# Embedding gathers, pairwise feature dot products and a three-layer MLP tower

A Trainium2 kernel in raw Bass, and a series of changes to it. Each change is traced through the code, then its result is given.

The kernel handles 2048 samples as 16 chunks of 128, with five hand-synchronised engine programs. The GPSIMD queue gathers 27 embedding rows per sample into 18 slots, and PE transposes them in groups of up to four through the PSUM bank `xt`. ACT and DVE then write a high and a low part into `xs`, so that PE can multiply them by equally split weights into `acc`. For each chunk PE also forms Gram blocks in `gram`, from which ACT and DVE build the pairwise products that complete the first layer; the second layer's transposes and sums share the bank `misc`, and DVE reduces the third layer into `y`. Counting semaphores order every hand-over, and the interactions and upper layers of every chunk but the last are interleaved with the first layer of later chunks.

## The inputs

The reference program's inputs, by name, type and shape:

~~~text
dense_ctx: float32 [2048, 16]
ids: int32 [2048, 27]
tbl_0: float32 [1000, 128]
tbl_1: float32 [125000, 128]
tbl_2: float32 [1000, 128]
tbl_3: float32 [1250, 128]
tbl_4: float32 [12500, 128]
tbl_5: float32 [1250, 128]
tbl_6: float32 [12500, 128]
tbl_7: float32 [1250, 128]
tbl_8: float32 [1250, 128]
tbl_9: float32 [1250, 128]
tbl_10: float32 [12500, 128]
tbl_11: float32 [1000, 128]
tbl_12: float32 [1000, 128]
tbl_13: float32 [1000, 128]
tbl_14: float32 [1250, 128]
tbl_15: float32 [12500, 128]
tbl_16: float32 [1250, 128]
tbl_17: float32 [1000, 128]
tbl_18: float32 [12500, 128]
tbl_19: float32 [1000, 128]
tbl_20: float32 [1000, 128]
tbl_21: float32 [12500, 128]
tbl_22: float32 [1250, 128]
tbl_23: float32 [1250, 128]
tbl_24: float32 [1000, 128]
tbl_25: float32 [1000, 128]
tbl_26: float32 [1000, 128]
W_top1: float32 [3823, 512]
b_top1: float32 [512]
W_top2: float32 [512, 256]
b_top2: float32 [256]
W_top3: float32 [256, 1]
~~~

## The kernel

This version passes the check below.

~~~python
from contextlib import ExitStack
import numpy as np
import concourse.bass as bass
from concourse import mybir
F32 = mybir.dt.float32
F32R = mybir.dt.float32r
ALU = mybir.AluOpType
ACT = mybir.ActivationFunctionType
P = 128
NF = 27
BATCH, DENSE, H1, H2 = 2048, 16, 512, 256
NC = BATCH // P
NPAIR = NF * (NF - 1) // 2
SHIFTS = NPAIR // NF
TAIL = NPAIR + DENSE + 1
KT = -(-TAIL // P)
KLAST = TAIL - (KT - 1) * P
NK = NF + KT
NT = NK + H2 * (H1 // P) // H1
GROUP = 4
NG = -(-NF // GROUP)
FP = 32
Q = P // FP
QUADS = P // (Q * Q)
SLOTS = 18
AHEAD = 6
STAGE = 4
def features(g):
    return range(g * GROUP, min((g + 1) * GROUP, NF))
def mlp_tower(nc, t, out):
    ids = t["ids"].rearrange("(c p) f -> c p f", p=P)
    dense = t["dense_ctx"].rearrange("(c t j) d -> c j t d", t=FP, j=Q)
    with ExitStack() as ctx:
        def sb(name, shape, dt=F32):
            return ctx.enter_context(nc.sbuf_tensor(name, shape, dt))
        def psum(name, shape):
            return ctx.enter_context(nc.psum_tensor(name, shape, F32))
        def sem(name):
            return ctx.enter_context(nc.semaphore(name))
        w1h = sb("w1_high", [P, NK, H1], F32R)
        w1l = sb("w1_low", [P, NK, H1], F32R)
        xs = [sb(f"x_split{i}", [P, 2, P, FP], F32R) for i in range(2)]
        rows = sb("rows", [P, SLOTS, P])
        AW = (NF + SHIFTS) * NF
        arena = sb("arena", [P, max(AW + NF * FP, STAGE * H1)])
        w_stage = arena[:, 0:STAGE * H1].rearrange("p (s n) -> p s n", s=STAGE)
        d_feat = arena[:, 0:NF * FP].rearrange("p (g t) -> p g t", t=FP)
        full = arena[:, 0:AW].rearrange("p (g f) -> p g f", f=NF)
        d_samp = arena[:, AW:AW + NF * FP].rearrange("p (g f) -> p g f", f=FP)
        h1 = arena[:, AW:AW + H1]
        h2 = arena[:, AW:AW + H2]
        packed = sb("packed", [P, KT * P])
        th = sb("turned_high", [P, H1 // P, P], F32R)
        tl = sb("turned_low", [P, H1 // P, P], F32R)
        w2h = sb("w2_high", [P, H1 // P, H2], F32R)
        w2l = sb("w2_low", [P, H1 // P, H2], F32R)
        b2 = sb("b2", [P, H2])
        w3 = sb("w3", [P, H2])
        ident = sb("ident", [P, P])
        idx = [sb(f"idx{i}", [P, NF], t["ids"].dtype) for i in range(2)]
        y = sb("y", [P, NC])
        yt = arena[0:NC, AW:AW + P]
        acc = [psum(f"acc{i}", [P, H1]) for i in range(2)]
        xt = psum("x_turned_bank", [P, GROUP, P])
        gram = [psum(f"gram{i}", [P, Q, 2, P]) for i in range(2)]
        misc = psum("misc", [P, H1])
        misc_turn = misc[:, :].rearrange("p (k b) -> p k b", b=P)
        gathered = [sem(f"gathered{s}") for s in range(SLOTS)]
        idx_in = [sem(f"idx_in{i}") for i in range(2)]
        w_in = [sem(f"w_in{s}") for s in range(STAGE)]
        w_high, w_low = sem("w_high"), sem("w_low")
        ident_in, consts_in, cleared = sem("ident_in"), sem("consts_in"), sem("cleared")
        dense_in, slots_freed = sem("dense_in"), sem("slots_freed")
        x_turned, x_high, x_low = sem("x_turned"), sem("x_high"), sem("x_low")
        gram_done, gram_read = sem("gram_done"), sem("gram_read")
        gram_half = sem("gram_half")
        d_turned, full_done, pack_done = sem("d_turned"), sem("full_done"), sem("pack_done")
        pair_turned, pair_high, pair_low = sem("pair_turned"), sem("pair_high"), sem("pair_low")
        acc_done, h1_done = sem("acc_done"), sem("h1_done")
        h1_turned, h1t_high, h1t_low = sem("h1_turned"), sem("h1t_high"), sem("h1t_low")
        fc2_done, h2_done, y_done = sem("fc2_done"), sem("h2_done"), sem("y_done")
        y_turned, y_copied, stored = sem("y_turned"), sem("y_copied"), sem("stored")
        CONSTS = 2 * 16
        def tile_rows(k):
            return KLAST if k == NK - 1 else P
        def weights_before(g):
            return range((g - 1) * GROUP + AHEAD if g else 0, min(g * GROUP + AHEAD, NT))
        def split_tile(k):
            n = tile_rows(k)
            if k < NK:
                return w1h[0:n, k, :], w1l[0:n, k, :]
            ks = slice((k - NK) * (H1 // H2), (k - NK + 1) * (H1 // H2))
            return [w[:, ks, :].rearrange("p k n -> p (k n)") for w in (w2h, w2l)]
        def slot_of(par, f):
            n = par * NF + f
            return n % SLOTS, n // SLOTS
        USES = 2 * NF // SLOTS
        block = ctx.enter_context(nc.Block())
        @block.sync
        def _(sp):
            def load_ids(m, par, c):
                sp.dma_start(idx[par][:, :], ids[c]).then_inc(idx_in[par], 16)
            def load_dense(c):
                for j in range(Q):
                    sp.dma_start(packed[FP * j:FP * j + FP, NPAIR:NPAIR + DENSE],
                                 dense[c, j]).then_inc(dense_in, 16)
            load_ids(0, 0, 0)
            sp.dma_start(ident[:, :], t["ident"]).then_inc(ident_in, 16)
            load_ids(0, 1, 1)
            w2_tiles = t["W_top2"].rearrange("(t k p) n -> t p k n", p=P, k=H1 // H2)
            for k in range(NT):
                n, stage, a = tile_rows(k), w_stage[:, k % STAGE], (k - NF) * P
                if k >= STAGE:
                    sp.wait_ge(w_low, k - STAGE + 1)
                if k < NF:
                    sp.dma_start(stage, t["w1"][k * P:(k + 1) * P]).then_inc(w_in[k % STAGE], 16)
                elif k < NK:
                    sp.dma_start(stage[0:n], t["w1_tail"][a:a + n]).then_inc(w_in[k % STAGE], 16)
                else:
                    sp.dma_start(stage.rearrange("p (k n) -> p k n", n=H2), w2_tiles[k - NK]).then_inc(w_in[k % STAGE], 16)
            sp.dma_start(b2[:, :], t["b_top2"].to_broadcast([P, H2])).then_inc(consts_in, 16)
            sp.dma_start(w3[:, :], t["W_top3"].to_broadcast([P, H2])).then_inc(consts_in, 16)
            sp.wait_ge(cleared, 1)
            load_dense(0)
            def chunk(m, par, last=False):
                c = 2 * m + par
                if not last:
                    sp.wait_ge(x_turned, (c + 1) * NF)
                    load_ids(m, par, c + 2)
                if not (last and par == 1):
                    sp.wait_ge(pair_turned, c + 1)
                    load_dense(c + 1)
            with sp.Fori(0, NC // 2 - 1) as m:
                for par in range(2):
                    chunk(m, par)
            for par in range(2):
                chunk(NC // 2 - 1, par, last=True)
            sp.wait_ge(y_copied, 1)
            sp.dma_start(out.rearrange("(c p) o -> c (p o)", p=P), yt).then_inc(stored, 16)
            sp.wait_ge(stored, 16)
        @block.gpsimd
        def _(pool):
            def gathers(m, par, first=False):
                pool.wait_ge(idx_in[par], 16 * (m + 1))
                for f in range(NF):
                    slot, _ = slot_of(par, f)
                    n = par * NF + f - SLOTS
                    if n >= 0 or not first:
                        pool.wait_ge(x_turned, m * (2 * NF) + n + 1)
                    if not first:
                        pool.sem_inc(slots_freed, 1)
                    nc.gpsimd.indirect_dma_start(
                        rows[:, slot, :], None, t[f"tbl_{f}"],
                        bass.IndirectOffsetOnAxis(ap=idx[par][:, f:f + 1], axis=0),
                    ).then_inc(gathered[slot], 16)
            for par in range(2):
                gathers(0, par, first=True)
            with pool.Fori(1, NC // 2) as m:
                for par in range(2):
                    gathers(m, par)
        @block.tensor
        def _(pe):
            def turn(m, par, f):
                slot, use = slot_of(par, f)
                pe.wait_ge(gathered[slot], (m * USES + use + 1) * 16)
                if f % GROUP == 0 and not (isinstance(m, int) and m == 0 and par == 0 and f == 0):
                    pe.wait_ge(x_low, (m * 2 + par) * NG + f // GROUP)
                nc.tensor.transpose(xt[:, f % GROUP, :], rows[:, slot, :], ident[:, :]).then_inc(x_turned, 1)
            def turn_group(m, par, g):
                for f in features(g):
                    turn(m, par, f)
            def fc1(m, par, fs, first=False):
                for f in fs:
                    if f == 0 and not first:
                        pe.wait_ge(h1_done, m * 2 + par - 1)
                    if f % GROUP == 0:
                        pe.wait_ge(x_low, (m * 2 + par) * NG + f // GROUP + 1)
                    if first and par == 0:
                        pe.wait_ge(w_low, f + 1)
                    xh, xl = xs[par][:, 0, :, f], xs[par][:, 1, :, f]
                    nc.tensor.matmul(acc[par][:, :], xh, w1h[:, f, :], start=f == 0, stop=False)
                    nc.tensor.matmul(acc[par][:, :], xh, w1l[:, f, :], start=False, stop=False)
                    nc.tensor.matmul(acc[par][:, :], xl, w1h[:, f, :], start=False, stop=False)
            def grams(m, par, q):
                if isinstance(m, int) and m == 0 and par == 0 and q < 2:
                    pe.wait_ge(cleared, 1)
                else:
                    pe.wait_ge(gram_read, (m * 2 + par) * QUADS + q - 1)
                for i in range(Q):
                    s = (q * Q + i) * Q
                    mm = nc.tensor.matmul(gram[q % 2][:, i, :, :], xs[par][:, 0, s:s + Q, :],
                                          xs[par][:, :, s:s + Q, :], start=True, stop=True)
                mm.then_inc(gram_done, 1)
            def turn_pairs(m, par, c):
                pe.wait_ge(pack_done, c + 1)
                pe.wait_ge(dense_in, (c + 1) * (Q * 16))
                if not (isinstance(c, int) and c == 0):
                    pe.wait_ge(h2_done, c)
                for k in range(KT):
                    tr = nc.tensor.transpose(misc_turn[:, k, :], packed[:, k * P:(k + 1) * P], ident[:, :])
                tr.then_inc(pair_turned, 1)
            def fc1_pairs(m, par, c):
                pe.wait_ge(pair_high, c + 1)
                if isinstance(c, int) and c == 0:
                    pe.wait_ge(w_low, NK)
                size = [P] * (KT - 1) + [KLAST]
                for k, n in enumerate(size):
                    nc.tensor.matmul(acc[par][:, :], th[0:n, k, :], w1h[0:n, NF + k, :], start=False, stop=False)
                    nc.tensor.matmul(acc[par][:, :], th[0:n, k, :], w1l[0:n, NF + k, :], start=False, stop=False)
                pe.wait_ge(pair_low, c + 1)
                for k, n in enumerate(size):
                    mm = nc.tensor.matmul(acc[par][:, :], tl[0:n, k, :], w1h[0:n, NF + k, :],
                                          start=False, stop=k == KT - 1)
                mm.then_inc(acc_done, 1)
            def turn_h1(c):
                pe.wait_ge(h1_done, c + 1)
                for k in range(H1 // P):
                    tr = nc.tensor.transpose(misc_turn[:, k, :], h1[:, k * P:(k + 1) * P], ident[:, :])
                tr.then_inc(h1_turned, 1)
            def fc2(c):
                pe.wait_ge(h1t_low, c + 1)
                if isinstance(c, int) and c == 0:
                    pe.wait_ge(w_low, NT)
                for k in range(H1 // P):
                    nc.tensor.matmul(misc[:, 0:H2], th[:, k, :], w2h[:, k, :], start=k == 0, stop=False)
                    nc.tensor.matmul(misc[:, 0:H2], th[:, k, :], w2l[:, k, :], start=False, stop=False)
                for k in range(H1 // P):
                    mm = nc.tensor.matmul(misc[:, 0:H2], tl[:, k, :], w2h[:, k, :], start=False, stop=k == H1 // P - 1)
                mm.then_inc(fc2_done, 1)
            def before(m, par):
                return (m, 0) if par else (m - 1, 1)
            def chunk(m, par, first=False, last=False):
                c = 2 * m + par
                pm, pp = before(m, par)
                for g in range(NG):
                    fs = features(g)
                    turn_group(*((m, par, g + 1) if g + 1 < NG else (m, 1, 0) if par == 0 else (m + 1, 0, 0)))
                    if g == 0 and not first:
                        turn_h1(c - 2)
                    if g < QUADS // 2:
                        grams(pm, pp, 2 * g)
                    fc1(m, par, fs[:1] if g == 6 else fs[:2], first)
                    if g == 6:
                        fc1_pairs(pm, pp, c - 1)
                    if g < QUADS // 2:
                        grams(pm, pp, 2 * g + 1)
                    if g == 1 and not first:
                        fc2(c - 2)
                    fc1(m, par, fs[1:] if g == 6 else fs[2:], first)
                    if g == 5:
                        turn_pairs(pm, pp, c - 1)
            def first_chunk():
                turn_group(0, 0, 0)
                for g in range(NG):
                    fs, ahead = list(features(g)), list(features(g + 1)) if g + 1 < NG else []
                    for f in ahead[:2]:
                        turn(0, 0, f)
                    fc1(0, 0, fs[:1], first=True)
                    for f in ahead[2:]:
                        turn(0, 0, f)
                    fc1(0, 0, fs[1:], first=True)
                turn_group(0, 1, 0)
            def last_chunk():
                m, c = NC // 2 - 1, NC - 1
                turn_group(m, 1, 1)
                turn_h1(c - 2)
                for q in range(QUADS):
                    grams(m, 0, q)
                    fc1(m, 1, [q])
                    if q in (1, 3, 5):
                        turn_group(m, 1, (q + 3) // 2)
                    if q == 4:
                        fc2(c - 2)
                fc1(m, 1, [8])
                turn_group(m, 1, 5)
                fc1(m, 1, [9, 10])
                turn_group(m, 1, 6)
                fc1(m, 1, [11, 12, 13])
                turn_pairs(m, 0, c - 1)
                fc1(m, 1, [14, 15])
                fc1_pairs(m, 0, c - 1)
                grams(m, 1, 0)
                fc1(m, 1, [16])
                grams(m, 1, 1)
                turn_h1(c - 1)
                grams(m, 1, 2)
                fc1(m, 1, [17])
                grams(m, 1, 3)
                fc1(m, 1, [18])
                grams(m, 1, 4)
                fc2(c - 1)
                grams(m, 1, 5)
                fc1(m, 1, [19])
                grams(m, 1, 6)
                fc1(m, 1, [20])
                grams(m, 1, 7)
                fc1(m, 1, range(21, NF))
                turn_pairs(m, 1, c)
                fc1_pairs(m, 1, c)
                turn_h1(c)
                fc2(c)
            pe.wait_ge(ident_in, 16)
            first_chunk()
            chunk(0, 1, first=True)
            with pe.Fori(1, NC // 2 - 1) as m:
                for par in range(2):
                    chunk(m, par)
            chunk(NC // 2 - 1, 0)
            last_chunk()
            pe.wait_ge(y_done, NC)
            nc.tensor.transpose(misc[0:NC, 0:P], y[:, :], ident[:, :]).then_inc(y_turned, 1)
        @block.scalar
        def _(act):
            def high(m, par, g):
                n = len(features(g))
                a = g * GROUP
                act.wait_ge(x_turned, (m * 2 + par) * NF + a + n)
                nc.scalar.copy(xs[par][:, 0, :, a:a + n].rearrange("p s f -> p f s"), xt[:, 0:n, :]).then_inc(x_high, 1)
            def w_split(k):
                act.wait_ge(w_in[k % STAGE], 16 * (k // STAGE + 1))
                nc.scalar.copy(split_tile(k)[0], w_stage[0:tile_rows(k), k % STAGE, :]).then_inc(w_high, 1)
            def half_high(c, q):
                act.wait_ge(gram_done, c * QUADS + q + 1)
                if q == 0:
                    if isinstance(c, int) and c == 0:
                        act.wait_ge(w_low, NT)
                    else:
                        act.wait_ge(pack_done, c)
                for j in range(Q):
                    a = FP * j
                    d = d_feat[a:a + FP, :, q * Q:(q + 1) * Q].rearrange("p g t -> p t g")
                    ins = nc.scalar.mul(d, gram[q % 2][a:a + FP, :, 0, a:a + NF], 0.5)
                ins.then_inc(gram_half, 1)
            def pack(c):
                act.wait_ge(full_done, 2 * (c + 1))
                if not (isinstance(c, int) and c == 0):
                    act.wait_ge(pair_turned, c)
                diagonals = bass.AP(full.tensor, full.offset + NF, [list(full.ap[0]), [NF, SHIFTS], [NF + 1, NF]])
                nc.scalar.copy(packed[:, 0:NPAIR].rearrange("p (k f) -> p k f", f=NF), diagonals).then_inc(pack_done, 1)
            def pairs_high(c):
                act.wait_ge(pair_turned, c + 1)
                nc.scalar.copy(th[:, 0:KT, :].rearrange("p k (t j) -> p k j t", j=Q),
                               misc_turn[:, 0:KT, :].rearrange("p k (j t) -> p k j t", j=Q)).then_inc(pair_high, 1)
            def relu1(par, c):
                act.wait_ge(acc_done, c + 1)
                nc.scalar.activation(h1, acc[par][:, :], ACT.Relu).then_inc(h1_done, 1)
            def h1_copy(c):
                act.wait_ge(h1_turned, c + 1)
                nc.scalar.copy(th[:, :, :], misc_turn).then_inc(h1t_high, 1)
            def chunk(m, par, first=False):
                c = 2 * m + par
                for g in range(NG):
                    high(*((m, par, g + 1) if g + 1 < NG else (m, 1, 0) if par == 0 else (m + 1, 0, 0)))
                    if g == 0 and not first:
                        h1_copy(c - 2)
                    if g < QUADS // 2:
                        half_high(c - 1, 2 * g)
                        half_high(c - 1, 2 * g + 1)
                    if g == 4:
                        pack(c - 1)
                    if g == 5:
                        pairs_high(c - 1)
                    if g == 6:
                        relu1(1 - par, c - 1)
            def first_chunk():
                for g in range(NG + 1):
                    for k in weights_before(g):
                        w_split(k)
                    high(*((0, 0, g) if g < NG else (0, 1, 0)))
            def last_chunk():
                m, c = NC // 2 - 1, NC - 1
                high(m, 1, 1)
                h1_copy(c - 2)
                for q in range(QUADS):
                    half_high(c - 1, q)
                    if q in (1, 3, 5):
                        high(m, 1, (q + 3) // 2)
                high(m, 1, 5)
                pack(c - 1)
                high(m, 1, 6)
                pairs_high(c - 1)
                relu1(0, c - 1)
                half_high(c, 0)
                half_high(c, 1)
                h1_copy(c - 1)
                for q in range(2, QUADS):
                    half_high(c, q)
                pack(c)
                pairs_high(c)
                relu1(1, c)
                h1_copy(c)
            first_chunk()
            chunk(0, 1, first=True)
            with act.Fori(1, NC // 2 - 1) as m:
                for par in range(2):
                    chunk(m, par)
            chunk(NC // 2 - 1, 0)
            last_chunk()
        @block.vector
        def _(dve):
            def low(m, par, g):
                n = len(features(g))
                a = g * GROUP
                dve.wait_ge(x_high, (m * 2 + par) * NG + g + 1)
                nc.vector.tensor_tensor(xs[par][:, 1, :, a:a + n].rearrange("p s f -> p f s"), xt[:, 0:n, :],
                                        xs[par][:, 0, :, a:a + n].rearrange("p s f -> p f s").bitcast(F32),
                                        ALU.subtract).then_inc(x_low, 1)
            def w_split(k):
                n = tile_rows(k)
                dve.wait_ge(w_high, k + 1)
                whole, (high, low_part) = w_stage[0:n, k % STAGE, :], split_tile(k)
                nc.vector.tensor_tensor(low_part, whole, high.bitcast(F32), ALU.subtract).then_inc(w_low, 1)
            def add_low(c, q):
                dve.wait_ge(gram_half, c * QUADS + q + 1)
                for j in range(Q):
                    a = FP * j
                    d = d_feat[a:a + FP, :, q * Q:(q + 1) * Q].rearrange("p g t -> p t g")
                    ins = nc.vector.tensor_tensor(d, gram[q % 2][a:a + FP, :, 1, a:a + NF], d, ALU.add)
                ins.then_inc(gram_read, 1)
            def fill_full(c):
                dve.wait_ge(gram_read, (c + 1) * QUADS)
                if not (isinstance(c, int) and c == 0):
                    dve.wait_ge(h2_done, c)
                    dve.wait_ge(y_done, c)
                nc.vector.transpose(d_samp.rearrange("p g f -> p (g f)"), d_feat.rearrange("p g t -> p (g t)")).then_inc(d_turned, 1)
                dve.wait_ge(d_turned, c + 1)
                for a, n in ((0, NF), (NF, SHIFTS)):
                    nc.vector.tensor_tensor(full[:, a:a + n, :], d_samp[:, 0:n, 0:NF],
                                            d_samp[:, 0:NF, 0:n].rearrange("p f g -> p g f"),
                                            ALU.add).then_inc(full_done, 1)
            def pairs_low(c):
                dve.wait_ge(pair_high, c + 1)
                nc.vector.tensor_tensor(tl[:, 0:KT, :].rearrange("p k (t j) -> p k j t", j=Q),
                                        misc_turn[:, 0:KT, :].rearrange("p k (j t) -> p k j t", j=Q),
                                        th[:, 0:KT, :].rearrange("p k (t j) -> p k j t", j=Q).bitcast(F32),
                                        ALU.subtract).then_inc(pair_low, 1)
            def h1_low(c):
                dve.wait_ge(h1t_high, c + 1)
                nc.vector.tensor_tensor(tl[:, :, :], misc_turn, th[:, :, :].bitcast(F32), ALU.subtract).then_inc(h1t_low, 1)
            def result(c):
                dve.wait_ge(fc2_done, c + 1)
                if isinstance(c, int) and c == 0:
                    dve.wait_ge(consts_in, CONSTS)
                nc.vector.tensor_tensor(h2, misc[:, 0:H2], b2[:, :], ALU.add).then_inc(h2_done, 1)
                dve.wait_ge(h2_done, c + 1)
                col = y[:, c:c + 1] if isinstance(c, int) else y[:, bass.ds(c, 1)]
                nc.vector.scalar_tensor_tensor(h2, h2, 0.0, w3[:, :], ALU.max, ALU.mult, accum_out=col).then_inc(y_done, 1)
            def chunk(m, par, first=False):
                c = 2 * m + par
                for g in range(NG):
                    low(*((m, par, g + 1) if g + 1 < NG else (m, 1, 0) if par == 0 else (m + 1, 0, 0)))
                    if g == 0 and not first:
                        h1_low(c - 2)
                    if g < QUADS // 2:
                        add_low(c - 1, 2 * g)
                        add_low(c - 1, 2 * g + 1)
                    if g == 1 and not first:
                        result(c - 2)
                    if g == 4:
                        fill_full(c - 1)
                    if g == 5:
                        pairs_low(c - 1)
            def first_chunk():
                for g in range(NG + 1):
                    for k in weights_before(g):
                        w_split(k)
                    low(*((0, 0, g) if g < NG else (0, 1, 0)))
            def last_chunk():
                m, c = NC // 2 - 1, NC - 1
                low(m, 1, 1)
                h1_low(c - 2)
                for q in range(QUADS):
                    add_low(c - 1, q)
                    if q in (1, 3, 5):
                        low(m, 1, (q + 3) // 2)
                    if q == 4:
                        result(c - 2)
                low(m, 1, 5)
                fill_full(c - 1)
                low(m, 1, 6)
                pairs_low(c - 1)
                for q in range(QUADS):
                    add_low(c, q)
                    if q == 1:
                        h1_low(c - 1)
                    if q == 4:
                        result(c - 1)
                fill_full(c)
                pairs_low(c)
                h1_low(c)
                result(c)
            for x in xs:
                for part in range(2):
                    nc.vector.memset(x[:, part, :, NF:FP].bitcast(F32), 0.0)
            nc.vector.memset(packed[:, NPAIR + DENSE:TAIL], 1.0)
            nc.vector.memset(packed[:, TAIL:], 0.0).then_inc(cleared, 1)
            first_chunk()
            chunk(0, 1, first=True)
            with dve.Fori(1, NC // 2 - 1) as m:
                for par in range(2):
                    chunk(m, par)
            chunk(NC // 2 - 1, 0)
            last_chunk()
            dve.wait_ge(y_turned, 1)
            nc.vector.tensor_copy(yt, misc[0:NC, 0:P]).then_inc(y_copied, 1)
def kernel(**inputs):
    import numpy as _np
    import concourse.bacc as _bacc
    from concourse import mybir as _mybir
    from concourse.bass_utils import run_bass_kernel_spmd as _run
    nc = _bacc.Bacc("TRN2", target_bir_lowering=False, num_devices=1, dynamic_dma_scratch_size=6144)
    given = {k: _np.ascontiguousarray(v) for k, v in inputs.items()}
    w1 = given.pop("W_top1")
    b1 = given.pop("b_top1")
    at = {}
    for i, j in zip(*_np.triu_indices(NF, k=1)):
        at[int(i), int(j)] = len(at)
    order = [at[min(f, (f + k) % NF), max(f, (f + k) % NF)] for k in range(1, SHIFTS + 1) for f in range(NF)]
    pair_rows = w1[NF * P:NF * P + NPAIR][_np.array(order)]
    given["w1"] = w1[:NF * P]
    given["w1_tail"] = _np.concatenate([pair_rows, w1[NF * P + NPAIR:], b1[None, :]], axis=0)
    given["b_top2"] = given["b_top2"].reshape(1, H2)
    given["W_top3"] = given["W_top3"].reshape(1, H2)
    given["ident"] = _np.eye(P, dtype=_np.float32)
    arrays, tensors = {}, {}
    for name, a in given.items():
        a = _np.ascontiguousarray(a)
        arrays[f"in_{name}_dram"] = a
        tensors[name] = nc.dram_tensor(f"in_{name}_dram", a.shape, _mybir.dt.from_np(a.dtype), kind="ExternalInput").ap()
    out = nc.dram_tensor("out_0_dram", (BATCH, 1), F32, kind="ExternalOutput").ap()
    mlp_tower(nc, tensors, out)
    r = _run(nc, [arrays], core_ids=[0])
    return r.results[0]["out_0_dram"]
~~~

## The check

Each version is built for the chip and then run in the instruction-level simulator with its race detector on. The run must end, and the outputs must be finite and agree with the reference within bounds. A version can fail by a data race (a PSUM bank conflict among them), a semaphore race, a deadlock, NaN or inf, wrong values, a read of memory that it has not written, or a refusal by the build. The simulator fills memory that was never written with NaN and refuses most reads of bytes that still belong to an earlier tile.

## Change 1, to the kernel above

~~~diff
--- before.py
+++ after.py
@@ -217,15 +217,19 @@
                 for k in range(H1 // P):
                     tr = nc.tensor.transpose(misc_turn[:, k, :], h1[:, k * P:(k + 1) * P], ident[:, :])
                 tr.then_inc(h1_turned, 1)
-            def fc2(c):
-                pe.wait_ge(h1t_low, c + 1)
+            def fc2(c, bank=misc):
+                pe.wait_ge(h1t_high, c + 1)
+                if bank is misc:
+                    pe.wait_ge(h1t_low, c + 1)
                 if isinstance(c, int) and c == 0:
                     pe.wait_ge(w_low, NT)
                 for k in range(H1 // P):
-                    nc.tensor.matmul(misc[:, 0:H2], th[:, k, :], w2h[:, k, :], start=k == 0, stop=False)
-                    nc.tensor.matmul(misc[:, 0:H2], th[:, k, :], w2l[:, k, :], start=False, stop=False)
+                    nc.tensor.matmul(bank[:, 0:H2], th[:, k, :], w2h[:, k, :], start=k == 0, stop=False)
+                    nc.tensor.matmul(bank[:, 0:H2], th[:, k, :], w2l[:, k, :], start=False, stop=False)
+                if bank is not misc:
+                    pe.wait_ge(h1t_low, c + 1)
                 for k in range(H1 // P):
-                    mm = nc.tensor.matmul(misc[:, 0:H2], tl[:, k, :], w2h[:, k, :], start=False, stop=k == H1 // P - 1)
+                    mm = nc.tensor.matmul(bank[:, 0:H2], tl[:, k, :], w2h[:, k, :], start=False, stop=k == H1 // P - 1)
                 mm.then_inc(fc2_done, 1)
             def before(m, par):
                 return (m, 0) if par else (m - 1, 1)
@@ -267,38 +271,35 @@
                 for q in range(QUADS):
                     grams(m, 0, q)
                     fc1(m, 1, [q])
-                    if q in (1, 3, 5):
-                        turn_group(m, 1, (q + 3) // 2)
+                    if q == 1:
+                        turn_group(m, 1, 2)
+                    if q == 3:
+                        fc2(c - 2)
                     if q == 4:
-                        fc2(c - 2)
-                fc1(m, 1, [8])
+                        turn_group(m, 1, 3)
+                fc1(m, 1, [8, 9])
+                turn_group(m, 1, 4)
+                fc1(m, 1, [10, 11])
+                turn_pairs(m, 0, c - 1)
+                fc1(m, 1, [12])
+                fc1_pairs(m, 0, c - 1)
                 turn_group(m, 1, 5)
-                fc1(m, 1, [9, 10])
+                fc1(m, 1, [13])
+                turn_h1(c - 1)
+                fc1(m, 1, [14])
                 turn_group(m, 1, 6)
-                fc1(m, 1, [11, 12, 13])
-                turn_pairs(m, 0, c - 1)
-                fc1(m, 1, [14, 15])
-                fc1_pairs(m, 0, c - 1)
-                grams(m, 1, 0)
-                fc1(m, 1, [16])
-                grams(m, 1, 1)
-                turn_h1(c - 1)
-                grams(m, 1, 2)
-                fc1(m, 1, [17])
-                grams(m, 1, 3)
-                fc1(m, 1, [18])
-                grams(m, 1, 4)
                 fc2(c - 1)
-                grams(m, 1, 5)
-                fc1(m, 1, [19])
-                grams(m, 1, 6)
-                fc1(m, 1, [20])
-                grams(m, 1, 7)
-                fc1(m, 1, range(21, NF))
+                fc1(m, 1, [15])
+                pe.wait_ge(x_low, NC * NG)
+                for q in range(QUADS):
+                    grams(m, 1, q)
+                    if q % 2:
+                        fc1(m, 1, [16 + q // 2])
+                fc1(m, 1, range(16 + QUADS // 2, NF))
                 turn_pairs(m, 1, c)
                 fc1_pairs(m, 1, c)
                 turn_h1(c)
-                fc2(c)
+                fc2(c, acc[0])
             pe.wait_ge(ident_in, 16)
             first_chunk()
             chunk(0, 1, first=True)
@@ -373,17 +374,16 @@
                 h1_copy(c - 2)
                 for q in range(QUADS):
                     half_high(c - 1, q)
-                    if q in (1, 3, 5):
-                        high(m, 1, (q + 3) // 2)
-                high(m, 1, 5)
+                    if q in (1, 4):
+                        high(m, 1, 2 + q // 4)
                 pack(c - 1)
-                high(m, 1, 6)
+                high(m, 1, 4)
                 pairs_high(c - 1)
                 relu1(0, c - 1)
-                half_high(c, 0)
-                half_high(c, 1)
+                high(m, 1, 5)
                 h1_copy(c - 1)
-                for q in range(2, QUADS):
+                high(m, 1, 6)
+                for q in range(QUADS):
                     half_high(c, q)
                 pack(c)
                 pairs_high(c)
@@ -437,11 +437,11 @@
             def h1_low(c):
                 dve.wait_ge(h1t_high, c + 1)
                 nc.vector.tensor_tensor(tl[:, :, :], misc_turn, th[:, :, :].bitcast(F32), ALU.subtract).then_inc(h1t_low, 1)
-            def result(c):
+            def result(c, bank=misc):
                 dve.wait_ge(fc2_done, c + 1)
                 if isinstance(c, int) and c == 0:
                     dve.wait_ge(consts_in, CONSTS)
-                nc.vector.tensor_tensor(h2, misc[:, 0:H2], b2[:, :], ALU.add).then_inc(h2_done, 1)
+                nc.vector.tensor_tensor(h2, bank[:, 0:H2], b2[:, :], ALU.add).then_inc(h2_done, 1)
                 dve.wait_ge(h2_done, c + 1)
                 col = y[:, c:c + 1] if isinstance(c, int) else y[:, bass.ds(c, 1)]
                 nc.vector.scalar_tensor_tensor(h2, h2, 0.0, w3[:, :], ALU.max, ALU.mult, accum_out=col).then_inc(y_done, 1)
@@ -471,24 +471,23 @@
                 h1_low(c - 2)
                 for q in range(QUADS):
                     add_low(c - 1, q)
-                    if q in (1, 3, 5):
-                        low(m, 1, (q + 3) // 2)
-                    if q == 4:
+                    if q == 3:
                         result(c - 2)
+                    if q in (1, 4):
+                        low(m, 1, 2 + q // 4)
+                fill_full(c - 1)
+                low(m, 1, 4)
+                pairs_low(c - 1)
                 low(m, 1, 5)
-                fill_full(c - 1)
+                h1_low(c - 1)
                 low(m, 1, 6)
-                pairs_low(c - 1)
+                result(c - 1)
                 for q in range(QUADS):
                     add_low(c, q)
-                    if q == 1:
-                        h1_low(c - 1)
-                    if q == 4:
-                        result(c - 1)
                 fill_full(c)
                 pairs_low(c)
                 h1_low(c)
-                result(c)
+                result(c, acc[0])
             for x in xs:
                 for part in range(2):
                     nc.vector.memset(x[:, part, :, NF:FP].bitcast(F32), 0.0)
~~~

The change reorders the last chunk on PE, ACT and DVE, adds a `pe.wait_ge(x_low, NC * NG)`, and puts the final `fc2` in `acc[0]` with its `h1t_low` wait moved later. Two things are to be checked: whether the three engines' `last_chunk` orders let every wait be met, and whether `acc[0]`, `misc`, `th` and `tl` are each overwritten only after their last readers finish.

For chunk 14, PE runs `fc1_pairs`, `turn_group(m, 1, 5)`, `turn_h1`, `turn_group(m, 1, 6)`, `fc2`. ACT runs `pairs_high`, `relu1`, `high(m, 1, 5)`, `h1_copy`, `high(m, 1, 6)`; DVE runs `pairs_low`, `low(m, 1, 5)`, `h1_low`, `low(m, 1, 6)`, `result`. All three keep one sequence, so each wait names an earlier step; groups 2 and 3 likewise follow `q` 1 and 4 on each engine. `low(m, 1, 6)` raises `x_low` to 16 × 7 = 112 without needing chunk 14's `fc2_done`, so PE's new wait is met.

`relu1(0, c - 1)` reads `acc[0]` last and raises `h1_done` to 15; `turn_h1(c)` waits for 16 ahead of the final `fc2`. For `misc`, `turn_pairs` waits on `h2_done`, `turn_h1` follows `fc1_pairs` and its `pair_low` wait, and `fc2` into `misc` first waits on `h1t_low`. The `acc[0]` form reads `tl` after that wait.

`pairs_high` waits for transposes behind `fc2`, `h1_copy` for transposes behind `fc1_pairs`. The Trainium skill ("TensorE: Matmul & The Clock Gate") has matmuls complete in program order, so `th` is free; `tl` follows through `pair_high` and `h1t_high`.

Verdict: it passes the check.

Result: the version passed the check.

## Change 2, to the kernel above

~~~diff
--- before.py
+++ after.py
@@ -83,8 +83,6 @@
         CONSTS = 2 * 16
         def tile_rows(k):
             return KLAST if k == NK - 1 else P
-        def weights_before(g):
-            return range((g - 1) * GROUP + AHEAD if g else 0, min(g * GROUP + AHEAD, NT))
         def split_tile(k):
             n = tile_rows(k)
             if k < NK:
@@ -363,10 +361,13 @@
                     if g == 6:
                         relu1(1 - par, c - 1)
             def first_chunk():
-                for g in range(NG + 1):
-                    for k in weights_before(g):
+                k = 0
+                for g in range(NG):
+                    for k in range(k, min(g * GROUP + AHEAD, NT)):
                         w_split(k)
-                    high(*((0, 0, g) if g < NG else (0, 1, 0)))
+                    k = min(g * GROUP + AHEAD, NT)
+                    high(0, 0, g)
+                high(0, 1, 0)
             def last_chunk():
                 m, c = NC // 2 - 1, NC - 1
                 high(m, 1, 1)
@@ -461,10 +462,13 @@
                     if g == 5:
                         pairs_low(c - 1)
             def first_chunk():
-                for g in range(NG + 1):
-                    for k in weights_before(g):
+                k = 0
+                for g in range(NG):
+                    for k in range(k, min(g * GROUP + AHEAD, NT)):
                         w_split(k)
-                    low(*((0, 0, g) if g < NG else (0, 1, 0)))
+                    k = min(g * GROUP + AHEAD, NT)
+                    low(0, 0, g)
+                low(0, 1, 0)
             def last_chunk():
                 m, c = NC // 2 - 1, NC - 1
                 low(m, 1, 1)
~~~

The change removes `weights_before` and has `first_chunk` on ACT and DVE track the next weight tile in a running `k`, with the final `high` and `low` calls moved out of the loop. Two things are to be checked: whether reusing `k` as loop variable and cursor splits each tile once and in order, and whether the `w_split` calls bring `w_low` to every count awaited, `NT` included.

`range(k, min(g * GROUP + AHEAD, NT))` is evaluated once, before the loop rebinds `k`, and the next line sets `k` to the end of that range. The ranges are 0 to 5, 6 to 9, and so on up to 26 to 29 for `g` = 6. No tile is split twice or out of order, but `range(NG)` has 7 trips and no `w_split` follows it, so tiles 30 and 31 are never split.

`w_low` is raised only by DVE's `w_split`, so it ends at 30. That meets `pe.wait_ge(w_low, NK)`, which is 30, and SP's largest wait, 31 − 4 + 1 = 28. In `chunk(0, 1, first=True)` ACT reaches `half_high(0, 0)` and waits for `NT` = 32.

ACT stops there, so `gram_half` stays 0. DVE finishes `low(0, 1, 1)` and stops in `add_low(0, 0)`, which wants `gram_half` 1, so `gram_read` stays 0. PE issues `grams` for `q` 0 and 1 on `cleared` alone, then stops at `q` 2, which needs `gram_read` 2 − 1 = 1. Nothing is left to raise `w_low`, and the three engines stand.

Verdict: it deadlocks.

Result: the version deadlocked.

~~~text
DeadlockException: Deadlock detected!
simulate(): machine quiescent with 64 timeline(s) still parked — deadlock:
  core 0 I-1025: parked on DeviceAcquire { device: Engine { engine: PE, component: WAIT_STAGE }, role: OTHER, parts: DeviceParts { mask: 65535, mode: 0 } }
  core 0 I-1025: parked on SemWait { wait: SyncWait { sync_type: semaphore, id: 135, ant_name: Some("gram_read"), wait_mode: sem_ge_imm, wait_value: Some(1), wait_reg: None }, receive_overhead_ns: 29 }
  core 0 I-1026: parked on DeviceAcquire { device: Engine { engine: PE, component: WAIT_STAGE }, role: OTHER, parts: DeviceParts { mask: 65535, mode: 0 } }
  core 0 I-1027: parked on DeviceAcquire { device: Engine { engine: PE, component: WAIT_STAGE }, role: OTHER, parts: DeviceParts { mask: 65535, mode: 0 } }
[cut]
~~~

## Change 3, on top of change 1

~~~diff
--- before.py
+++ after.py
@@ -330,8 +330,7 @@
                 for j in range(Q):
                     a = FP * j
                     d = d_feat[a:a + FP, :, q * Q:(q + 1) * Q].rearrange("p g t -> p t g")
-                    ins = nc.scalar.mul(d, gram[q % 2][a:a + FP, :, 0, a:a + NF], 0.5)
-                ins.then_inc(gram_half, 1)
+                    nc.scalar.mul(d, gram[q % 2][a:a + FP, :, 0, a:a + NF], 0.5).then_inc(gram_half, 1)
             def pack(c):
                 act.wait_ge(full_done, 2 * (c + 1))
                 if not (isinstance(c, int) and c == 0):
@@ -411,9 +410,9 @@
                 whole, (high, low_part) = w_stage[0:n, k % STAGE, :], split_tile(k)
                 nc.vector.tensor_tensor(low_part, whole, high.bitcast(F32), ALU.subtract).then_inc(w_low, 1)
             def add_low(c, q):
-                dve.wait_ge(gram_half, c * QUADS + q + 1)
                 for j in range(Q):
                     a = FP * j
+                    dve.wait_ge(gram_half, c * (QUADS * Q) + q * Q + j + 1)
                     d = d_feat[a:a + FP, :, q * Q:(q + 1) * Q].rearrange("p g t -> p t g")
                     ins = nc.vector.tensor_tensor(d, gram[q % 2][a:a + FP, :, 1, a:a + NF], d, ALU.add)
                 ins.then_inc(gram_read, 1)
~~~

The change makes each of the `Q` multiplies in `half_high` increment `gram_half`, and has `add_low` wait before each of its adds instead of once. Two things are to be checked: whether the threshold `c * (QUADS * Q) + q * Q + j + 1` names exactly the multiply that wrote the `d_feat` slice being added, and whether `gram_read` implies that both engines have finished with `gram[q % 2]`.

`half_high` runs through the chunks in order with `q` from 0 to 7, and each call now adds 4 to `gram_half`, 32 per chunk. Multiply `j` therefore brings the count to c × 32 + q × 4 + j + 1, the threshold that `add_low` uses for the same `j`. Both set `a = FP * j`, so the multiply and the add name the same 32 partitions and the same `Q` columns of `d_feat`, from `q * Q` on. No other line waits on `gram_half`.

`gram_read` still rises once per call, on the add with `j` = 3. That add has waited for all four multiplies, and three adds stand ahead of it on DVE. The Trainium skill ("PSUM — Partial Sum Buffer") calls the ScalarE and VectorE queues strict FIFO, so the count means both engines are done with `gram[q % 2]`.

While DVE reads partitions 32j to 32j + 31, ACT's next reads of `gram` are in later quadrants or in the other buffer, since the add waited for its own multiply and PE refills this buffer after `gram_read`. The same page lets two engines use different quadrants of one bank.

Verdict: it passes the check.

Result: the version passed the check.

## Change 4, on top of change 1

~~~diff
--- before.py
+++ after.py
@@ -283,19 +283,19 @@
                 turn_pairs(m, 0, c - 1)
                 fc1(m, 1, [12])
                 fc1_pairs(m, 0, c - 1)
-                turn_group(m, 1, 5)
                 fc1(m, 1, [13])
                 turn_h1(c - 1)
-                fc1(m, 1, [14])
+                turn_group(m, 1, 5)
+                fc1(m, 1, [14, 15])
+                fc2(c - 1)
                 turn_group(m, 1, 6)
-                fc2(c - 1)
-                fc1(m, 1, [15])
+                fc1(m, 1, [16, 17])
                 pe.wait_ge(x_low, NC * NG)
                 for q in range(QUADS):
                     grams(m, 1, q)
                     if q % 2:
-                        fc1(m, 1, [16 + q // 2])
-                fc1(m, 1, range(16 + QUADS // 2, NF))
+                        fc1(m, 1, [18 + q // 2])
+                fc1(m, 1, range(18 + QUADS // 2, NF))
                 turn_pairs(m, 1, c)
                 fc1_pairs(m, 1, c)
                 turn_h1(c)
@@ -380,8 +380,8 @@
                 high(m, 1, 4)
                 pairs_high(c - 1)
                 relu1(0, c - 1)
+                h1_copy(c - 1)
                 high(m, 1, 5)
-                h1_copy(c - 1)
                 high(m, 1, 6)
                 for q in range(QUADS):
                     half_high(c, q)
@@ -478,10 +478,10 @@
                 fill_full(c - 1)
                 low(m, 1, 4)
                 pairs_low(c - 1)
+                h1_low(c - 1)
                 low(m, 1, 5)
-                h1_low(c - 1)
+                result(c - 1)
                 low(m, 1, 6)
-                result(c - 1)
                 for q in range(QUADS):
                     add_low(c, q)
                 fill_full(c)
~~~

The change moves the second-to-last chunk's `turn_h1`, `h1_copy`, `h1_low`, `fc2` and `result` earlier relative to feature groups 5 and 6, and shifts the `fc1` features around the final `grams`. Two things are to be checked: whether the new orders on PE, ACT and DVE pass `xt` and `misc` along without a circular wait, and whether `fc1` takes each feature once, after its group's `x_low`.

For chunk 14, PE now runs `fc1_pairs`, `turn_h1`, `turn_group(m, 1, 5)`, `fc2`, `turn_group(m, 1, 6)`. ACT runs `relu1`, `h1_copy`, `high(m, 1, 5)`, `high(m, 1, 6)`; DVE runs `pairs_low`, `h1_low`, `low(m, 1, 5)`, `result`, `low(m, 1, 6)`. The order agrees on all three, so every wait points back. For `xt`, groups 5 and 6 wait for `x_low` 110 and 111, raised by the `low` of groups 4 and 5. For `misc`, `fc1_pairs` has waited for `pair_low` 15 before `turn_h1` writes, `fc2` waits for `h1t_low` 15, and `turn_pairs(m, 1, c)` waits for `h2_done` 15 from `result`.

After feature 12, `fc1` takes 13, then 14 and 15, then 16 and 17. The loop's odd `q` give `18 + q // 2`, 18 to 21, and the last range covers 22 to 26. Feature 16 waits for `x_low` 110, its own group's count. `pe.wait_ge(x_low, NC * NG)`, 112, precedes `grams` and features 18 onward; `low(m, 1, 6)` supplies it after a `result` whose `fc2` PE has already issued.

Verdict: it passes the check.

Result: the version passed the check.
